# A change to a kernel

A Trainium2 kernel in raw Bass. Each change is traced through the code before it is run; then its result is given, and at the end why.

## The inputs

From the reference program:

~~~python
kernel_name = 'mk_flamingo_gated_d1_seqx_r8_c08eb0'
~~~

The reference program's inputs, by name, type and shape:

~~~text
x: float32 [64, 64, 128]
ctx_512: float32 [64, 64, 64]
g_xattn: float32 [1]
g_ffn: float32 [1]
L0_xattn_Wq: float32 [128, 128]
L0_xattn_bq: float32 [128]
L0_xattn_Wk: float32 [64, 128]
L0_xattn_bk: float32 [128]
L0_xattn_Wv: float32 [64, 128]
L0_xattn_bv: float32 [128]
L0_ffn_Wr: float32 [128, 8]
L0_ffn_br: float32 [8]
L0_ffn_W1: float32 [8, 128, 512]
L0_ffn_W2: float32 [8, 512, 128]
~~~

## The kernel

This version passes the check below. Parts that the changes do not touch are left out, as marked.

~~~python
from contextlib import ExitStack
import concourse.bass as bass
from concourse import mybir
P = 128
F32 = mybir.dt.float32
BF16 = mybir.dt.bfloat16
I32 = mybir.dt.int32
ALU = mybir.AluOpType
ACT = mybir.ActivationFunctionType
AX = mybir.AxisListType
LN_EPS = 1e-5
GT = 4
RING = 6
DEEP = 4
ROUTED = 8
VALUES = ROUTED
MEAN, RSTD, SCALE, TOKEN, ROW = 128, 129, 130, 131, 132
def after(eng, s, g, each=1):
    if g >= 0:
        eng.wait_ge(s, (g + 1) * each)
def attention_moe(nc, x, ctx_in, g_xattn, g_ffn, Wq, bq, Wk, bk, Wv, bv, Wr, br, W1, W2, out):
    B, S, D = x.shape
    KD = ctx_in.shape[2]
    KA = KD + 1
    E, _, F = W1.shape
    WR_AT = 96
    WR_END = WR_AT + E
    QR = P
    XW = E + D
    VW = XW + 1
    N = B * S
    TILES = N // P
    NG = TILES // GT
    FC = F // P
    FFN_TILES = (N + E * (P - 1)) // P
    REGION = N + P
    STAGES = [(NG // 2, 9), (3 * NG // 4, 17), (NG, FFN_TILES)]
    STAGE_TILES = [(0 if s == 0 else STAGES[s - 1][1], t) for s, (_, t) in enumerate(STAGES)]
    STAGE_OF_GROUP = [min(s for s, (groups, _) in enumerate(STAGES) if g < groups) for g in range(NG)]
    STAGE_AT = {groups: s for s, (groups, _) in enumerate(STAGES)}
    BATCHES = [(0, 0, 5), (0, 5, 4), (1, 9, 4), (1, 13, 4), (2, 17, 6), (2, 23, 6), (2, 29, 5), (2, 34, 5)]
    BATCH_AT = {first: i for i, (_, first, _) in enumerate(BATCHES)}
# ... lines 43 to 50 stand in the diff
    assert (E - 1) * REGION // P + 1 < 256
    assert ROW == D + 4 and E == ROUTED and KA <= WR_AT and P - WR_AT == 32
    scratch = nc.dram_tensor("scratch", (E * REGION, ROW), F32, kind="Internal").ap()
    x_tok = x.rearrange("b s d -> (b s) d").rearrange("(t p) d -> p t d", p=P)
    ctx_tok = ctx_in.rearrange("b s d -> (b s) d").rearrange("(t p) d -> p t d", p=P)
    out_tok = out.rearrange("b s d -> (b s) d")
    with ExitStack() as stack:
        def sb(name, shape, dt=F32):
            return stack.enter_context(nc.sbuf_tensor(name, shape, dt))
        def sem(name):
            return stack.enter_context(nc.semaphore(name))
        def bank(name, n=1):
            return stack.enter_context(nc.psum_tensor(name, [P, n, 512], F32))
        x_all = sb("x_all", [P, TILES, XW])
        w1_sb = sb("w1_sb", [P, E * F])
        w2_sb = sb("w2_sb", [P, E * FC * D])
        wq_sb = sb("wq_sb", [P, D])
        wk_sb = sb("wk_sb", [KA, D])
# ... lines 69 to 90 stand in the diff
        rows = sb("rows", [P, TILES, E + ROW])
        row_at = sb("row_at", [P, TILES], I32)
        ctx_sb = [sb(f"ctx_{g}", [P, GT, KA]) for g in range(NG)]
        stats1 = sb("stats1", [P, TILES, 6])
# ... lines 95 to 99 left out
        rowmax = sb("rowmax", [P, GT])
        shifted = [sb(f"shifted_{i}", [P, GT, S]) for i in range(2)]
        probs = [sb(f"probs_{i}", [P, GT, S]) for i in range(2)]
# ... lines 103 to 148 left out
        ones_row = sb("ones_row", [1, P])
# ... lines 150 to 157 left out
        bank_x, bank_q, bank_s, bank_p = (bank("bank_x")[:, 0, :], bank("bank_q")[:, 0, :],
                                          bank("bank_s")[:, 0, :], bank("bank_p")[:, 0, :])
        banks_v, banks_o = bank("banks_v", 2), bank("banks_o", 2)
        s_ps = bank_s[:, 0:GT * S].rearrange("p (t k) -> p t k", t=GT)
        pT_ps = bank_p[:, 0:GT * S].rearrange("p (t k) -> p t k", t=GT)
        l1_ps = bank_q[:, 0:P].rearrange("p (t r) -> p t r", t=GT)
# ... lines 164 to 181 stand in the diff
            sem("expert_w_in"))
        ident_ready, zeroed, ctx_ones, consts_ready, ids_ready, table_consts = (
            sem("ident_ready"), sem("zeroed"), sem("ctx_ones"), sem("consts_ready"), sem("ids_ready"),
            sem("table_consts"))
# ... lines 186 to 193 stand in the diff
            sem("std1_ready"))
        xn_ready, xnT_copied, ctxT_copied, qT_copied, probs_ready, probsT_copied, v_copied, exp_ready = (
            sem("xn_ready"), sem("xnT_copied"), sem("ctxT_copied"), sem("qT_copied"), sem("probs_ready"),
            sem("probsT_copied"), sem("v_copied"), sem("exp_ready"))
        xnT_done, ctxT_done, qT_done, scores_done, probsT_done, v_done, attn_done, routeT_done, prefix_done = (
            sem("xnT_done"), sem("ctxT_done"), sem("qT_done"), sem("scores_done"), sem("probsT_done"),
            sem("v_done"), sem("attn_done"), sem("routeT_done"), sem("prefix_done"))
        max_done, shifted_ready, x_routed, sums_done, x2_ready, bn2, aggregated2, ln2_stats = (
            sem("max_done"), sem("shifted_ready"), sem("x_routed"), sem("sums_done"), sem("x2_ready"),
            sem("bn2"), sem("aggregated2"), sem("ln2_stats"))
        rstd2_ready = sem("rstd2_ready")
        scaled_done, logits_ready, routing, recip_done, onehot_ready, place_done, placed = (
# ... lines 206 to 210 left out
        counts_done, counts_copied, table_step, table_ready = (
# ... lines 212 to 219 left out
        def live(g):
            return 0 <= g < NG
        def x_of(g, t):
            return x_all[:, g * GT + t, E:XW]
        def group(g):
            return slice(g * GT, (g + 1) * GT)
        def column(g, c):
            return rows[:, group(g), E + c:E + c + 1]
        def lead(j):
            return 4 if j < 10 else 3 if j < 20 else 2
# ... lines 230 to 266 stand in the diff
            at_regs = [sp.alloc_register(f"tile{m}") for m in range(RING)]
            def load_tiles(first, n):
                sp.reg_load(at_regs[0:n], tile_at[0:1, first:first + n])
                for u, r in enumerate(at_regs[0:n]):
                    at = sp.snap(r, min_val=0, max_val=E * REGION - P)
                    sp.dma_start(tok[first + u][:], scratch[bass.ds(at, P), :]).then_inc(tok_in[first + u], 16)
            for s in range(len(STAGES)):
                sp.wait_ge(table_ready, s + 1)
                sp.wait_ge(scattered[s], 16 * GT * STAGE_OF_GROUP.count(s))
                if s == LAST_STAGE:
                    sp.wait_ge(guards_written, 16)
                for stage, first, n in BATCHES:
                    if stage == s:
                        load_tiles(first, n)
            sp.wait_ge(tok_out, 16 * FFN_TILES)
# ... lines 282 to 287 stand in the diff
                                    pattern=[[-1, P]], channel_multiplier=1).then_inc(ident_ready, 1)
            nc.gpsimd.memset(ctx_sb[0][:, :, KD:KA], 1.0)
            nc.gpsimd.memset(ctx_sb[1][:, :, KD:KA], 1.0).then_inc(ctx_ones, 1)
            nc.gpsimd.memset(before[:], 0.0)
            nc.gpsimd.memset(wqk_sb[:, KA:WR_AT], 0.0)
# ... lines 293 to 314 stand in the diff
            nc.gpsimd.memset(so_far[0][:], 0.0)
# ... lines 316 to 319 left out
            for g in range(2, NG):
# ... lines 321 to 345 stand in the diff
                    out=scratch, out_offset=bass.IndirectOffsetOnAxis(ap=row_at[:, g * GT + t:g * GT + t + 1], axis=0),
                    in_=rows[:, g * GT + t, E:E + ROW], in_offset=None
                    ).then_inc(scattered[STAGE_OF_GROUP[g]], 16)
            rstd2(0)
            nc.gpsimd.iota(tile_row[:], [[P, MOST]], base=P, channel_multiplier=0,
                           allow_small_or_imprecise_dtypes=True)
            nc.gpsimd.iota(region_of[:], [[REGION, E]], base=0, channel_multiplier=0,
# ... lines 353 to 389 stand in the diff
            w_regs = [act.alloc_register(f"wa{m}") for m in range(RING)]
            w_at = {}
            def experts_of(i):
# ... lines 393 to 395 left out
                for u, r in enumerate(w_regs[0:n]):
                    w_at[first + u] = act.snap(r, min_val=0, max_val=(E - 1) * F)
            def copy_w1(j):
                if j in BATCH_AT:
                    experts_of(BATCH_AT[j])
# ... lines 401 to 407 stand in the diff
                    nc.scalar.activation(xn[g % 3][:, t, :], x_of(g, t), ACT.Identity, bias=mv1[:, at, 3:4],
                                         scale=mv1[:, at, 2:3]).then_inc(xn_ready, 1)
# ... lines 410 to 424 left out
            def copy_v(g):
                act.wait_ge(v_done, g + 1)
                after(act, attn_done, g - 2)
                nc.scalar.copy(values[g % 2][:].rearrange("p (b t) c -> p b t c", b=2), v_ps).then_inc(v_copied, 1)
            def copy_probsT(g):
                act.wait_ge(probsT_done, g + 1)
# ... lines 431 to 439 stand in the diff
                nc.scalar.activation(exp_neg[g % 2][:], logits[:], ACT.Exp, scale=-1.0).then_inc(exp_ready, 1)
            def gelu(j):
                act.wait_ge(h_done, j + 1)
# ... lines 443 to 450 stand in the diff
            copy_qT(0)
            copy_ctxT(1)
            for k in range(NG):
                if k == 0:
                    copy_xnT(1)
                else:
                    if live(k + 2):
                        copy_ctxT(k + 2)
                exp_scores(k)
# ... lines 460 to 506 stand in the diff
                                            ALU.add, ALU.mult).then_inc(xn_ready_dve, 1)
            def transpose_weights():
                dve.wait_ge(wT_ready, 1)
                nc.vector.tensor_copy(wqT_sb[:], wT_ps)
                nc.vector.tensor_copy(wkT_sb[:], wkT_ps).then_inc(wT_copied, 1)
            def fold_weights():
                dve.wait_ge(folded, 1)
                dve.wait_ge(zeroed, 2)
                nc.vector.tensor_copy(wqk_sb[:, 0:KA], wqk_ps)
                nc.vector.tensor_copy(bqk_sb[0:KA, :], bqk_ps).then_inc(folded_copied, 1)
# ... lines 517 to 520 left out
            def scale_weights():
# ... lines 522 to 526 left out
                nc.vector.memset(wvg_sb[KD:KA, XW:VW], 1.0).then_inc(wvg_ones, 1)
# ... lines 528 to 530 left out
            def fold_value_weights():
                dve.wait_ge(wvgr_done, 1)
# ... lines 533 to 538 stand in the diff
                nc.vector.tensor_tensor(shifted[g % 2][:], s_ps, rowmax[:].unsqueeze(2).broadcast_to([P, GT, S]),
                                        ALU.subtract).then_inc(shifted_ready, 1)
# ... lines 541 to 547 stand in the diff
                dve.wait_ge(prefix_done, g + 1)
                nc.vector.tensor_tensor(place_of[:], pf_ps(g), onehot[g % 2][:], ALU.mult).then_inc(place_done, 1)
            def place_rows(g):
                dve.wait_ge(place_done, g + 1)
                with nc.allow_low_precision(reason="whole numbers below 2**24 are exact"):
                    nc.vector.tensor_reduce(row_at[:, group(g)], place_of[:], AX.X, ALU.add).then_inc(placed, 1)
            def scale_logits(g):
                dve.wait_ge(rstd2_ready, g + 1)
                nc.vector.tensor_tensor(scaled[:], rows[:, group(g), 0:E], column(g, RSTD).broadcast_to(wide), ALU.mult
                                        ).then_inc(scaled_done, 1)
            def bias_logits(g):
                dve.wait_ge(scaled_done, g + 1)
                after(dve, exp_ready, g - 1)
                nc.vector.tensor_tensor(logits[:], scaled[:], br_sb[:].unsqueeze(1).broadcast_to(wide), ALU.add
                                        ).then_inc(logits_ready, 1)
# ... lines 563 to 582 stand in the diff
            def bn_aggr2(g, t):
                return nc.vector.bn_aggr(rows[:, g * GT + t, E + MEAN:E + SCALE], stats2[:, t, :])
# ... lines 585 to 600 stand in the diff
                                            ).then_inc(routing, 1)
                if stats:
                    bn_stats2(s, 2)
# ... lines 604 to 606 left out
                if stats:
                    bn_stats2(s, 3).then_inc(bn2, 1)
# ... lines 609 to 644 left out
            def copy_counts(s):
                dve.wait_ge(counts_done, s + 1)
                dve.wait_ge(prefix_done, STAGES[s][0])
                nc.vector.tensor_copy(counts[s][:], cnt_ps[s][0:1, :]).then_inc(counts_copied, 1)
            def count_tiles(s):
                dve.wait_ge(table_consts, 1)
                dve.wait_ge(counts_copied, s + 1)
                wide = counts[s][:].unsqueeze(2).broadcast_to([1, E, TILES])
                if s < LAST_STAGE:
                    link(nc.vector.tensor_tensor(reached[:], wide, multiples[:, :, 1:TILES + 1], ALU.is_ge))
                else:
                    link(nc.vector.tensor_tensor(reached[:], wide, multiples[:, :, 0:TILES], ALU.is_gt))
                link(nc.vector.tensor_reduce(n_tiles[:], reached[:], AX.X, ALU.add))
            def sum_tiles(s):
                link(nc.vector.tensor_tensor(left[:], n_tiles[:], taken[s][:, 0:E], ALU.subtract))
                nc.vector.tensor_tensor(taken_step[:], taken[s][:, 1:E + 1], taken[s][:, 0:E], ALU.subtract)
                link(nc.vector.tensor_tensor_scan(end_tile[:, 1:E + 1], ones_e[:], left[:], 0.0, ALU.mult, ALU.add))
                link(nc.vector.tensor_scalar(region_step[:], taken_step[:], float(P), float(REGION), ALU.mult, ALU.add))
                link(nc.vector.scalar_tensor_tensor(out=row_step[:], in0=left[:], scalar=float(-P), in1=region_step[:],
                                                    op0=ALU.mult, op1=ALU.add))
            def pass_experts(s):
                tiles = STAGE_TILES[s][1] - STAGE_TILES[s][0]
                deep = [1, tiles, E]
                nc.vector.scalar_tensor_tensor(out=first_row[:, 0:tiles], in0=taken[s][:, 0:1].broadcast_to([1, tiles]),
                                               scalar=float(P), in1=tile_row[:, 0:tiles], op0=ALU.mult, op1=ALU.add)
                link(nc.vector.tensor_tensor(passed[:, 0:tiles, :], end_tile[:, 1:E + 1].unsqueeze(1).broadcast_to(deep),
                                             tile_no[:, 0:tiles, :], ALU.is_le))
                link(nc.vector.tensor_tensor(moved[:, 0:tiles, :], passed[:, 0:tiles, :],
                                             row_step[:].unsqueeze(1).broadcast_to(deep), ALU.mult))
# ... lines 674 to 714 left out
            def mask_repeats(j):
                t0 = STAGE_TILES[LAST_STAGE][0]
# ... lines 717 to 728 left out
            def copy_transposed(j):
                if j < FFN_TILES:
                    dve.wait_ge(toknT_done, j + 1)
                    after(dve, h_done, j - DEEP)
                    nc.vector.tensor_copy(toknT[j % DEEP][:], tT_ps).then_inc(toknT_copied, 1)
            def residual2(j):
                dve.wait_ge(y_done, j + 1)
                nc.vector.scalar_tensor_tensor(out=tok[j][:, 0:D], in0=y_ps[j % 2], scalar=tok[j][:, SCALE:TOKEN],
# ... lines 737 to 746 stand in the diff
            fold_value_weights()
            layer_stats1(2)
            dve.wait_ge(consts_ready, 1)
            dve.wait_ge(route_b_in, 16)
# ... lines 751 to 830 stand in the diff
                    copy_transposed(n)
# ... lines 832 to 834 left out
        def _(pe):
            def keep_busy(n, at=warm_ps):
                for _ in range(n):
                    nc.tensor.matmul(at, ident[:], ident[:], start=True, stop=True)
# ... lines 839 to 843 left out
            def transpose_xn(g):
                after(pe, ctxT_copied, min(g, NG - 1))
                for t in range(GT):
                    xn_of(g, t)
                    last = nc.tensor.transpose(bank_x[:, t * P:(t + 1) * P], xn[g % 3][:, t, :], ident[:])
                last.then_inc(xnT_done, 1)
            def transpose_ctx(g):
# ... lines 851 to 853 left out
                for t in range(GT):
                    last = nc.tensor.transpose(bank_x[0:KA, t * P:(t + 1) * P], ctx_sb[g][:, t, :], ident[:])
                last.then_inc(ctxT_done, 1)
            def project(g):
                pe.wait_ge(xnT_copied, g + 1)
                after(pe, qT_copied, g - 1)
                after(pe, x_routed, g - 1)
                nc.tensor.matmul(bank_q[0:QR, :], wqk_sb[:], xnT[g % 2][:], start=True, stop=True).then_inc(qT_done, 1)
# ... lines 862 to 868 stand in the diff
                        last = nc.tensor.matmul(s_ps[b * S:b * S + S, t, :], qT[g % 2][0:KA, cols], ctxT[g % 3][:, cols],
                                                start=True, stop=True)
                last.then_inc(scores_done, 1)
            def project_values(g):
                pe.wait_ge(ctxT_copied, g + 1)
                after(pe, v_copied, g - 1)
                for t in range(GT):
                    last = nc.tensor.matmul(v_ps[:, t // 2, t % 2, :], ctxT[g % 3][:, t * P:(t + 1) * P], wvg_sb[:],
                                            start=True, stop=True)
                last.then_inc(v_done, 1)
            def transpose_probs(g):
# ... lines 880 to 884 left out
                for t in range(GT):
                    for b in range(2):
                        half = slice(b * S, b * S + S)
                        last = nc.tensor.matmul(pT_ps[half, t, :], probs[g % 2][half, t, :], ident[half, half],
# ... lines 889 to 900 left out
            def transpose_route(g):
                pe.wait_ge(qT_copied, g + 1)
                for t in range(GT):
                    last = nc.tensor.transpose(l1_ps[:, t, :], qT[g % 2][WR_AT:QR, t * P:(t + 1) * P],
                                               ident[WR_AT:QR, WR_AT:QR])
                last.then_inc(routeT_done, 1)
            def count_groups(s):
                groups = STAGES[s][0]
                pe.wait_ge(onehot_ready, groups)
                nc.tensor.matmul(cnt_ps[s], ones_b[:], so_far[groups % 2][:], start=True, stop=True
                                 ).then_inc(counts_done, 1)
            def prefix(g):
                pe.wait_ge(onehot_ready, g + 1)
                pf, p = pf_ps(g), g % 2
                nc.tensor.matmul(pf, before[:], onehot[p][:], start=True, stop=False)
                for t in range(GT - 1):
                    nc.tensor.matmul(pf[:, t + 1:GT, :], ones_b[:],
                                     onehot[p][:, t:t + 1, :].broadcast_to([P, GT - 1 - t, E]),
                                     start=False, stop=False)
                nc.tensor.matmul(pf, ones_b[:], region_part[:], start=False, stop=False)
                nc.tensor.matmul(pf, ones_b[:], so_far[p][:].unsqueeze(1).broadcast_to([P, GT, E]),
                                 start=False, stop=True).then_inc(prefix_done, 1)
            pe.wait_ge(ident_ready, 1)
# ... lines 924 to 940 stand in the diff
            pe.wait_ge(wvg_scaled, 1)
            nc.tensor.transpose(wvgT_ps, wvg_sb[:, E:XW], ident[0:KA, 0:KA]).then_inc(wvgT_done, 1)
            keep_busy(4)
# ... lines 944 to 948 left out
            for k in range(NG):
# ... lines 950 to 955 left out
                    transpose_ctx(2)
# ... lines 957 to 962 stand in the diff
                else:
                    keep_busy(4, tT_ps)
# ... lines 965 to 967 left out
                else:
                    keep_busy(2, tT_ps)
                if live(k + 1):
                    transpose_route(k + 1)
# ... lines 972 to 981 stand in the diff
# ... lines 982 to 991 left out
            def up(j):
                if j < FFN_TILES:
# ... lines 994 to 996 left out
                    for c in range(FC):
                        last = nc.tensor.matmul(h_ps[j % DEEP][:, c * P:(c + 1) * P],
                                                w1_now[j % DEEP][:, c * P:(c + 1) * P], toknT[j % DEEP][:],
                                                start=True, stop=True)
                    last.then_inc(h_done, 1)
            def down(j):
                pe.wait_ge(gelu_done, j + 1)
                after(pe, y_added, j - 2)
                for c in range(FC):
# ... lines 1006 to 1034 stand in the diff
                    nc.tensor.matmul(repeats_ps, ones_row[:], repeats[:, 0:STAGE_TILES[LAST_STAGE][1] - STAGE_TILES[LAST_STAGE][0]],
# ... lines 1036 to 1057 left out
~~~

## The check

Each version is built for the chip and then run in the instruction-level simulator with its race detector on. The run must end, and the outputs must be finite and agree with the reference within bounds. A version can fail by a data race, a semaphore race, a deadlock, NaN or inf, wrong values, a read of memory that it has not written, or a refusal by the build. The simulator fills memory that was never written with NaN and refuses most reads of bytes that still belong to an earlier tile.

## Change 1, to the kernel above

~~~diff
--- before.py
+++ after.py
@@ -43,8 +43,7 @@
     BATCH_MIDDLE = {first + n // 2: i for i, (_, first, n) in enumerate(BATCHES)}
     LAST_STAGE = len(STAGES) - 1
     MOST = max(t1 - t0 for t0, t1 in STAGE_TILES)
-    STATS1 = [(0, 1), (1, 2), (2, 3), (3, 4)] + [(g, g + 2) for g in range(4, NG, 2)]
-    RANGE_OF = [max(i for i, (g0, _) in enumerate(STATS1) if g0 <= g) for g in range(NG)]
+    BIASED = NG - 3
     assert all(groups * GT * P - E * (P - 1) > (t - 1) * P for groups, t in STAGES[:-1])
     assert sum(n for _, _, n in BATCHES) == FFN_TILES and max(n for _, _, n in BATCHES) <= RING
     assert D == P and S == 64 and KD == 64 and GT * P == 512 and NG == 8 and F == 512
@@ -69,22 +68,22 @@
         wv_sb = sb("wv_sb", [KA, D])
         wvg_sb = sb("wvg_sb", [KA, VW])
         wvgT_sb = sb("wvgT_sb", [P, KA])
-        bq_col = sb("bq_col", [P, 1])
+        bq_row = sb("bq_row", [1, P])
         wr_sb = sb("wr_sb", [P, E])
         br_sb = sb("br_sb", [P, E])
-        gates = sb("gates", [P, 2])
+        gates = sb("gates", [1, 2])
         tanh_gates = sb("tanh_gates", [P, 2])
         gelu_table = sb("gelu_table", [P, 2])
         ident = sb("ident", [P, P])
         before = sb("before", [P, P], BF16)
         ones_b = sb("ones_b", [P, P], BF16)
-        minus_half = sb("minus_half", [P, 2 * GT])
+        minus_half = sb("minus_half", [P, GT])
         averaging = sb("averaging", [P, P])
         region_part = sb("region_part", [P, GT, E], BF16)
         region_of = sb("region_of", [1, E])
         first_wins = sb("first_wins", [P, GT, E])
         wqT_sb = sb("wqT_sb", [P, D])
-        wkT_sb = sb("wkT_sb", [P, KA])
+        wkT_sb = sb("wkT_sb", [P, KA + 1])
         wqk_sb = sb("wqk_sb", [P, QR])
         bqk_sb = sb("bqk_sb", [QR, 1])
         mv1 = sb("mv1", [P, TILES, 5])
@@ -164,18 +163,19 @@
         v_ps = banks_v[:, :, 0:2 * VW].rearrange("p b (t c) -> p b t c", c=VW)
         o_ps = banks_o[:, :, 0:2 * VW].rearrange("p b (t c) -> p b t c", c=VW)
         cnt_ps = [bank_p[:, 2 * P + 32:2 * P + 32 + E], bank_p[:, 2 * P + 40:2 * P + 40 + E], bank_s[:, 64:64 + E]]
-        wT_ps, wkT_ps = bank_p[:, 0:D], bank_p[:, D:D + KA]
+        wT_ps, wkT_ps, bq_ps = bank_p[:, 0:D], bank_p[:, D:D + KA + 1], bank_p[:, D + KA:D + KA + 1]
+        gates_ps = banks_v[:, 1, 0:2]
         wqk_ps, bqk_ps, wr_mean_ps = banks_v[:, 0, 0:KA], banks_v[0:KA, 0, KA:KA + 1], banks_o[:, 0, 0:E]
         wvgT_ps, wvgr_ps = banks_o[:, 1, 0:KA], banks_o[0:KA, 1, P:P + E]
         warm_ps = bank_s[:, 0:P]
         repeats_ps = bank_s[:, 0:STAGE_TILES[LAST_STAGE][1] - STAGE_TILES[LAST_STAGE][0]]
         tT_ps = bank_x[:, 0:P]
-        h_ps = [bank_q, bank_p, banks_v[:, 0, :], banks_v[:, 1, :]]
+        h_ps = [bank_q, banks_v[:, 0, :], banks_v[:, 1, :], bank_p]
         y_ps = [banks_o[:, 0, 0:D], banks_o[:, 1, 0:D]]
         def pf_ps(g):
             at = bank_p[:, 2 * P:2 * P + GT * E] if g < NG - 2 else bank_s[:, GT * E:2 * GT * E]
             return at.rearrange("p (t e) -> p t e", t=GT)
-        x_in = [sem(f"x_in{i}") for i in range(len(STATS1))]
+        x_in = [sem(f"x_in{g}") for g in range(NG)]
         ctx_in_sem = [sem(f"ctx_in{g}") for g in range(NG)]
         fold_w_in, gates_in, value_w_in, route_w_in, route_b_in, expert_w_in = (
             sem("fold_w_in"), sem("gates_in"), sem("value_w_in"), sem("route_w_in"), sem("route_b_in"),
@@ -186,8 +186,9 @@
         gates_ready, wvg_scaled, wvg_ones, wvgT_done, wvgT_copied, wvgr_done, wvgr_copied = (
             sem("gates_ready"), sem("wvg_scaled"), sem("wvg_ones"), sem("wvgT_done"), sem("wvgT_copied"),
             sem("wvgr_done"), sem("wvgr_copied"))
-        wT_ready, wT_copied, folded, folded_copied, wr_mean_done = (
-            sem("wT_ready"), sem("wT_copied"), sem("folded"), sem("folded_copied"), sem("wr_mean_done"))
+        wT_ready, wT_copied, folded, folded_copied, wr_mean_done, gates_spread = (
+            sem("wT_ready"), sem("wT_copied"), sem("folded"), sem("folded_copied"), sem("wr_mean_done"),
+            sem("gates_spread"))
         mean_negated, xn_ready_dve = sem("mean_negated"), sem("xn_ready_dve")
         bn1, aggregated1, ln1_stats, rstd1_ready, norm1_ready, std1_ready = (
             sem("bn1"), sem("aggregated1"), sem("ln1_stats"), sem("rstd1_ready"), sem("norm1_ready"),
@@ -230,37 +231,20 @@
         block = stack.enter_context(nc.Block())
         @block.sync
         def _(sp):
-            def load_x(i):
-                g0, g1 = STATS1[i]
-                sp.dma_start(x_all[:, g0 * GT:g1 * GT, E:XW], x_tok[:, g0 * GT:g1 * GT, :]).then_inc(x_in[i], 16)
+            def load_x(g):
+                sp.dma_start(x_all[:, group(g), E:XW], x_tok[:, group(g), :]).then_inc(x_in[g], 16)
             def load_ctx(g):
                 sp.dma_start(ctx_sb[g][:, :, 0:KD], ctx_tok[:, group(g), :]).then_inc(ctx_in_sem[g], 16)
-            def load_expert(e):
-                sp.dma_start(w1_sb[:, e * F:(e + 1) * F], W1.rearrange("e p f -> p e f")[:, e, :]
-                             ).then_inc(expert_w_in, 16)
-                sp.dma_start(w2_sb[:, e * F:(e + 1) * F].rearrange("p (c d) -> p c d", d=D),
-                             W2.rearrange("e (c p) d -> p (e c) d", p=P)[:, e * FC:(e + 1) * FC, :]
-                             ).then_inc(expert_w_in, 16)
             load_x(0)
             sp.dma_start(wq_sb[:], Wq).then_inc(fold_w_in, 16)
             load_ctx(0)
-            load_x(1)
-            sp.dma_start(gates[:, 0:1], g_xattn.partition_broadcast(P)).then_inc(gates_in, 16)
-            sp.dma_start(gates[:, 1:2], g_ffn.partition_broadcast(P)).then_inc(gates_in, 16)
-            sp.dma_start(wr_sb[:], Wr).then_inc(route_w_in, 16)
-            load_ctx(1)
-            load_x(2)
-            load_ctx(2)
-            load_x(3)
-            load_ctx(3)
-            load_x(4)
-            load_ctx(4)
-            load_ctx(5)
-            load_x(5)
-            load_ctx(6)
-            load_ctx(7)
-            for e in range(E):
-                load_expert(e)
+            for g in range(1, NG):
+                load_x(g)
+                load_ctx(g)
+            sp.dma_start(w1_sb[:].rearrange("p (e f) -> p e f", f=F), W1.rearrange("e p f -> p e f")
+                         ).then_inc(expert_w_in, 16)
+            sp.dma_start(w2_sb[:].rearrange("p (c d) -> p c d", d=D), W2.rearrange("e (c p) d -> p (e c) d", p=P)
+                         ).then_inc(expert_w_in, 16)
             sp.wait_ge(pads_ready, 1)
             sp.dma_start(scratch.rearrange("(e r) c -> r e c", r=REGION)[0:P, :, :],
                          pad_rows[:].unsqueeze(1).broadcast_to([P, E, ROW])).then_inc(guards_written, 16)
@@ -282,6 +266,7 @@
         @block.gpsimd
         def _(pool):
             nc.gpsimd.memset(minus_half[:], -0.5)
+            nc.gpsimd.memset(ones_row[:], 1.0)
             nc.gpsimd.memset(ident[:], 0.0).then_inc(zeroed, 1)
             pool.wait_ge(zeroed, 1)
             nc.gpsimd.affine_select(out=ident[:], in_=ident[:], compare_op=ALU.not_equal, fill=1.0, base=0,
@@ -293,22 +278,16 @@
             nc.gpsimd.memset(wqk_sb[:, WR_END:QR], 0.0)
             nc.gpsimd.memset(bqk_sb[:], 0.0)
             nc.gpsimd.memset(averaging[:], 1.0 / D).then_inc(zeroed, 1)
-            def rstd1(i):
-                g0, g1 = STATS1[i]
-                mean, var, rstd, shift, std = (mv1[:, g0 * GT:g1 * GT, c:c + 1] for c in range(5))
-                pool.wait_ge(ln1_stats, i + 1)
-                nc.gpsimd.tensor_tensor(rstd, var, minus_half[:, 0:(g1 - g0) * GT].unsqueeze(2), ALU.pow
-                                        ).then_inc(rstd1_ready, 1)
-            def norm1(i):
-                g0, g1 = STATS1[i]
-                mean, var, rstd, shift, std = (mv1[:, g0 * GT:g1 * GT, c:c + 1] for c in range(5))
-                pool.wait_ge(rstd1_ready, i + 1)
-                pool.wait_ge(mean_negated, i + 1)
+            def rstd1(g):
+                mean, var, rstd, shift, std = (mv1[:, group(g), c:c + 1] for c in range(5))
+                pool.wait_ge(ln1_stats, g + 1)
+                nc.gpsimd.tensor_tensor(rstd, var, minus_half[:].unsqueeze(2), ALU.pow).then_inc(rstd1_ready, 1)
+                pool.wait_ge(rstd1_ready, g + 1)
+                pool.wait_ge(mean_negated, g + 1)
                 nc.gpsimd.tensor_tensor(shift, mean, rstd, ALU.mult).then_inc(norm1_ready, 1)
                 nc.gpsimd.tensor_tensor(std, var, rstd, ALU.mult).then_inc(std1_ready, 1)
             nc.gpsimd.memset(ones_b[:], 1.0)
             rstd1(0)
-            norm1(0)
             pool.wait_ge(zeroed, 2)
             nc.gpsimd.affine_select(out=before[:], in_=before[:], compare_op=ALU.is_ge, fill=1.0, base=0,
                                     pattern=[[-1, P]], channel_multiplier=1)
@@ -321,25 +300,21 @@
                 last = nc.gpsimd.memset(ctx_sb[g][:, :, KD:KA], 1.0)
             last.then_inc(ctx_ones, 1)
             rstd1(1)
-            norm1(1)
             nc.gpsimd.iota(rows[:, :, E + TOKEN:E + ROW].bitcast(I32), [[P, TILES]], base=0, channel_multiplier=1
                            ).then_inc(ids_ready, 1)
             rstd1(2)
-            norm1(2)
             nc.gpsimd.memset(pad_rows[:, 0:TOKEN], 0.0)
             nc.gpsimd.iota(pad_rows[:, TOKEN:ROW].bitcast(I32), [[0, 1]], base=N,
                            channel_multiplier=0).then_inc(pads_ready, 1)
             rstd1(3)
-            norm1(3)
+            rstd1(4)
             nc.gpsimd.iota(multiples[:], [[0, E], [P, TILES + 1]], base=0, channel_multiplier=0,
                            allow_small_or_imprecise_dtypes=True)
-            rstd1(4)
-            norm1(4)
             nc.gpsimd.iota(tile_no[:], [[1, MOST], [0, E]], base=0, channel_multiplier=0,
                            allow_small_or_imprecise_dtypes=True)
             def rstd2(g):
                 pool.wait_ge(ln2_stats, g + 1)
-                nc.gpsimd.tensor_tensor(column(g, RSTD), column(g, RSTD), minus_half[:, 0:GT].unsqueeze(2), ALU.pow
+                nc.gpsimd.tensor_tensor(column(g, RSTD), column(g, RSTD), minus_half[:].unsqueeze(2), ALU.pow
                                         ).then_inc(rstd2_ready, 1)
             def scatter_rows(g, t):
                 nc.gpsimd.indirect_dma_start(
@@ -353,37 +328,52 @@
                            allow_small_or_imprecise_dtypes=True)
             nc.gpsimd.memset(end_tile[:, 0:1], 0.0)
             nc.gpsimd.memset(last_at[:, E:E + 1], 0.0)
-            nc.gpsimd.memset(ones_row[:], 1.0)
             nc.gpsimd.iota(row_no[:], [[0, 1]], base=0, channel_multiplier=1, allow_small_or_imprecise_dtypes=True)
             nc.gpsimd.memset(taken[0][:], 0.0)
             for s in range(1, len(STAGES)):
                 nc.gpsimd.memset(taken[s][:, E:E + 1], 0.0)
             nc.gpsimd.memset(ones_e[:], 1.0).then_inc(table_consts, 1)
             rstd1(5)
-            norm1(5)
+            rstd1(6)
             rstd2(1)
-            pool.wait_ge(ids_ready, 1)
-            for g in range(NG):
-                pool.wait_ge(rstd2_ready, g + 1)
-                pool.wait_ge(placed, g + 1)
-                scatter_rows(g, 0)
-                scatter_rows(g, 1)
-                if live(g + 2):
-                    rstd2(g + 2)
-                scatter_rows(g, 2)
-                scatter_rows(g, 3)
-            for j in range(FFN_TILES):
+            rstd1(7)
+            def scatter_tile(j):
                 pool.wait_ge(y_added, j + 1)
                 t0 = STAGE_TILES[LAST_STAGE][0]
                 at = tok[j][:, TOKEN:ROW].bitcast(I32) if j < t0 else token_at[:, j - t0:j - t0 + 1]
                 nc.gpsimd.indirect_dma_start(
                     out=out_tok, out_offset=bass.IndirectOffsetOnAxis(ap=at, axis=0),
                     in_=tok[j][:, 0:D], in_offset=None, bounds_check=N - 1, oob_is_err=False).then_inc(tok_out, 16)
+            pool.wait_ge(ids_ready, 1)
+            for g in range(NG - 2):
+                pool.wait_ge(rstd2_ready, g + 1)
+                pool.wait_ge(placed, g + 1)
+                scatter_rows(g, 0)
+                scatter_rows(g, 1)
+                scatter_rows(g, 2)
+                rstd2(g + 2)
+                scatter_rows(g, 3)
+            pool.wait_ge(rstd2_ready, NG)
+            pool.wait_ge(placed, NG - 1)
+            scatter_rows(NG - 2, 0)
+            for t in range(1, GT):
+                scatter_rows(NG - 2, t)
+                scatter_tile(t - 1)
+            scatter_tile(GT - 1)
+            pool.wait_ge(placed, NG)
+            for t in range(GT):
+                scatter_rows(NG - 1, t)
+                scatter_tile(GT + t)
+            for j in range(2 * GT, FFN_TILES):
+                scatter_tile(j)
         @block.scalar
         def _(act):
             act.dma_start(wk_sb[0:KD, :], Wk).then_inc(fold_w_in, 16)
             act.dma_start(wk_sb[KD:KA, :], bk.rearrange("(a d) -> a d", a=1)).then_inc(fold_w_in, 16)
-            act.dma_start(bq_col[:], bq.rearrange("(d a) -> d a", a=1)).then_inc(fold_w_in, 16)
+            act.dma_start(bq_row[:], bq.rearrange("(a d) -> a d", a=1)).then_inc(fold_w_in, 16)
+            act.dma_start(wr_sb[:], Wr).then_inc(route_w_in, 16)
+            act.dma_start(gates[:, 0:1], g_xattn.rearrange("(a d) -> a d", a=1)).then_inc(gates_in, 16)
+            act.dma_start(gates[:, 1:2], g_ffn.rearrange("(a d) -> a d", a=1)).then_inc(gates_in, 16)
             act.dma_start(wv_sb[0:KD, :], Wv).then_inc(value_w_in, 16)
             act.dma_start(wv_sb[KD:KA, :], bv.rearrange("(a d) -> a d", a=1)).then_inc(value_w_in, 16)
             act.dma_start(br_sb[:], br.partition_broadcast(P)).then_inc(route_b_in, 16)
@@ -401,7 +391,7 @@
                 after(act, h_done, j - DEEP)
                 nc.scalar.copy(w1_now[j % DEEP][:], w1_sb[:, bass.ds(w_at[j], F)]).then_inc(w1_copied, 1)
             def normalise1(g, t0=0, t1=GT):
-                act.wait_ge(norm1_ready, RANGE_OF[g] + 1)
+                act.wait_ge(norm1_ready, g + 1)
                 after(act, xnT_done, g - 3)
                 for t in range(t0, t1):
                     at = g * GT + t
@@ -431,9 +421,16 @@
                 after(act, attn_done, g - 2)
                 nc.scalar.copy(probsT[g % 2][:], pT_ps).then_inc(probsT_copied, 1)
             def exp_scores(g):
-                act.wait_ge(shifted_ready, g + 1)
                 after(act, probsT_done, g - 2)
-                nc.scalar.activation(probs[g % 2][:], shifted[g % 2][:], ACT.Exp).then_inc(probs_ready, 1)
+                if g < BIASED:
+                    act.wait_ge(shifted_ready, g + 1)
+                    nc.scalar.activation(probs[g % 2][:], shifted[g % 2][:], ACT.Exp).then_inc(probs_ready, 1)
+                else:
+                    act.wait_ge(max_done, g + 1)
+                    for t in range(GT):
+                        last = nc.scalar.activation(probs[g % 2][:, t, :], s_ps[:, t, :], ACT.Exp,
+                                                    bias=rowmax[:, t:t + 1])
+                    last.then_inc(probs_ready, 1)
             def exp_logits(g):
                 act.wait_ge(logits_ready, g + 1)
                 after(act, onehot_ready, g - 2)
@@ -443,8 +440,8 @@
                 after(act, y_done, j - DEEP)
                 nc.scalar.activation(hT[j % DEEP][:], h_ps[j % DEEP], ACT.Gelu).then_inc(gelu_done, 1)
             copy_ctxT(0)
-            act.wait_ge(gates_in, 32)
-            nc.scalar.activation(tanh_gates[:], gates[:], ACT.Tanh).then_inc(gates_ready, 1)
+            act.wait_ge(gates_spread, 1)
+            nc.scalar.activation(tanh_gates[:], gates_ps, ACT.Tanh).then_inc(gates_ready, 1)
             copy_xnT(0)
             act.wait_ge(folded_copied, 2)
             normalise1(1, 0, 1)
@@ -460,47 +457,46 @@
                 copy_v(k)
                 if k == 0:
                     copy_ctxT(2)
-                if live(k - 2):
-                    exp_logits(k - 2)
                 if live(k + 1):
                     copy_qT(k + 1)
                 copy_probsT(k)
+                if live(k - 2):
+                    exp_logits(k - 2)
                 if live(k + 2):
                     copy_xnT(k + 2)
                 if live(k + 3):
                     normalise1(k + 3)
-            act.wait_ge(expert_w_in, 16 * 2 * E)
-            for j in range(DEEP):
-                copy_w1(j)
+            act.wait_ge(expert_w_in, 16 * 2)
+            copy_w1(0)
+            copy_w1(1)
+            exp_logits(NG - 2)
             nc.scalar.activation(gelu_table[:], tanh_gates[:], ACT.Gelu)
+            copy_w1(2)
+            copy_w1(3)
             for j in range(FFN_TILES):
-                if j == 3:
-                    exp_logits(NG - 2)
+                if j == 4:
                     exp_logits(NG - 1)
                 gelu(j)
                 if j + DEEP < FFN_TILES:
                     copy_w1(j + DEEP)
         @block.vector
         def _(dve):
-            def begin_stats1(i, t0, t1):
-                dve.wait_ge(x_in[i], 16)
-                for t in range(t0, t1):
-                    last = nc.vector.bn_stats(stats1[:, t, :], x_of(0, t))
-                return last
-            def layer_stats1(i, begun=0):
-                g0, g1 = STATS1[i]
-                begin_stats1(i, g0 * GT + begun, g1 * GT).then_inc(bn1, 1)
-                dve.wait_ge(bn1, i + 1)
-                for t in range(g0 * GT, g1 * GT):
+            def layer_stats1(g):
+                dve.wait_ge(x_in[g], 16)
+                for t in range(g * GT, (g + 1) * GT):
+                    last = nc.vector.bn_stats(stats1[:, t, :], x_all[:, t, E:XW])
+                last.then_inc(bn1, 1)
+                dve.wait_ge(bn1, g + 1)
+                for t in range(g * GT, (g + 1) * GT):
                     last = nc.vector.bn_aggr(mv1[:, t, 0:2], stats1[:, t, :])
                 last.then_inc(aggregated1, 1)
-                dve.wait_ge(aggregated1, i + 1)
-                mean, var = (mv1[:, g0 * GT:g1 * GT, c:c + 1] for c in range(2))
+                dve.wait_ge(aggregated1, g + 1)
+                mean, var = (mv1[:, group(g), c:c + 1] for c in range(2))
+                nc.vector.tensor_scalar(var, var, LN_EPS, None, ALU.add).then_inc(ln1_stats, 1)
                 nc.vector.tensor_scalar(mean, mean, -1.0, None, ALU.mult).then_inc(mean_negated, 1)
-                nc.vector.tensor_scalar(var, var, LN_EPS, None, ALU.add).then_inc(ln1_stats, 1)
             def normalise(g, t0, t1):
-                dve.wait_ge(mean_negated, RANGE_OF[g] + 1)
-                dve.wait_ge(rstd1_ready, RANGE_OF[g] + 1)
+                dve.wait_ge(mean_negated, g + 1)
+                dve.wait_ge(rstd1_ready, g + 1)
                 for t in range(t0, t1):
                     at = g * GT + t
                     nc.vector.tensor_scalar(xn[g % 3][:, t, :], x_of(g, t), mv1[:, at, 0:1], mv1[:, at, 2:3],
@@ -533,6 +529,10 @@
                 nc.vector.tensor_copy(wvg_sb[:, 0:E], wvgr_ps).then_inc(wvgr_copied, 1)
             def softmax_shift(g):
                 dve.wait_ge(scores_done, g + 1)
+                if g >= BIASED:
+                    after(dve, probs_ready, g - 1)
+                    nc.vector.tensor_reduce(rowmax[:], s_ps, AX.X, ALU.max, negate=True).then_inc(max_done, 1)
+                    return
                 nc.vector.tensor_reduce(rowmax[:], s_ps, AX.X, ALU.max).then_inc(max_done, 1)
                 dve.wait_ge(max_done, g + 1)
                 after(dve, probs_ready, g - 2)
@@ -541,7 +541,7 @@
             wide = [P, GT, E]
             def route_x(g):
                 dve.wait_ge(routeT_done, g + 1)
-                dve.wait_ge(std1_ready, RANGE_OF[g] + 1)
+                dve.wait_ge(std1_ready, g + 1)
                 nc.vector.tensor_tensor(x_all[:, group(g), 0:E], l1_ps[:, :, 0:E], mv1[:, group(g), 4:5].broadcast_to(wide),
                                         ALU.mult).then_inc(x_routed, 1)
             def place_of_group(g):
@@ -563,20 +563,16 @@
             def sums(g):
                 dve.wait_ge(attn_done, g + 1)
                 nc.vector.reciprocal(inv_sum[:], o_ps[:, :, :, XW:VW]).then_inc(sums_done, 1)
-                dve.wait_ge(x_routed, g + 1)
-                dve.wait_ge(sums_done, g + 1)
             def residual(g, t):
                 at = g * GT + t
                 return nc.vector.scalar_tensor_tensor(
                     out=rows[:, at, 0:XW], in0=o_ps[:, t // 2, t % 2, 0:XW], scalar=inv_sum[:, t // 2, t % 2, :],
                     in1=x_all[:, at, :], op0=ALU.mult, op1=ALU.add)
-            def residual_first(g):
-                sums(g)
-                residual(g, 0)
-                residual(g, 1)
-            def residual_second(g):
-                residual(g, 2)
-                residual(g, 3).then_inc(x2_ready, 1)
+            def sums_ready(g):
+                dve.wait_ge(x_routed, g + 1)
+                dve.wait_ge(sums_done, g + 1)
+            def residual_last(g):
+                residual(g, GT - 1).then_inc(x2_ready, 1)
                 dve.wait_ge(x2_ready, g + 1)
             def bn_stats2(g, t):
                 return nc.vector.bn_stats(stats2[:, t, :], rows[:, g * GT + t, E:XW])
@@ -585,16 +581,14 @@
             def choose_and_stats(c, s):
                 chooses, stats = live(c), live(s)
                 done = c * ROUTING
+                if stats:
+                    bn_stats2(s, 0)
+                    bn_stats2(s, 1)
                 if chooses:
                     dve.wait_ge(exp_ready, c + 1)
                     nc.vector.tensor_scalar(one_plus[:], exp_neg[c % 2][:], 1.0, None, ALU.add).then_inc(routing, 1)
-                if stats:
-                    bn_stats2(s, 0)
-                if chooses:
                     dve.wait_ge(routing, done + 1)
                     nc.vector.tensor_reduce(least[:], one_plus[:], AX.X, ALU.min).then_inc(routing, 1)
-                if stats:
-                    bn_stats2(s, 1)
                 if chooses:
                     dve.wait_ge(routing, done + 2)
                     nc.vector.tensor_tensor(is_max[:], one_plus[:], least[:].broadcast_to(wide), ALU.is_equal
@@ -737,10 +731,9 @@
                                                in1=tok[j][:, 0:D], op0=ALU.mult, op1=ALU.add).then_inc(y_added, 1)
             layer_stats1(0)
             transpose_weights()
-            begin_stats1(1, GT, GT + 2)
             normalise(0, 0, GT)
             fold_weights()
-            layer_stats1(1, 2)
+            layer_stats1(1)
             scale_weights()
             normalise(1, 1, GT)
             transpose_value_weights()
@@ -751,80 +744,97 @@
             for k in range(NG):
                 route_x(k)
                 if live(k - 1):
-                    residual_first(k - 1)
+                    sums(k - 1)
                 softmax_shift(k)
-                if live(k - 2):
-                    scale_logits(k - 2)
                 if live(k - 3):
                     place_of_group(k - 3)
-                if live(k - 2):
-                    bias_logits(k - 2)
+                if live(k - 1):
+                    sums_ready(k - 1)
+                    residual(k - 1, 0)
                 if live(k - 3):
                     place_rows(k - 3)
                 if k - 2 in STAGE_AT:
                     copy_counts(STAGE_AT[k - 2])
                 if live(k - 1):
-                    residual_second(k - 1)
+                    residual(k - 1, 1)
+                if live(k - 2):
+                    scale_logits(k - 2)
+                if live(k - 1):
+                    residual(k - 1, 2)
+                if live(k - 2):
+                    bias_logits(k - 2)
+                if live(k - 1):
+                    residual_last(k - 1)
+                if k == NG - 1:
+                    sum_tiles(0)
+                    pass_experts(0)
+                    place_tiles(0)
                 if k == 0:
                     normalise(2, 0, GT)
-                if k < 3:
-                    layer_stats1(k + 3)
+                    layer_stats1(3)
+                    layer_stats1(4)
                 choose_and_stats(k - 2, k - 1)
-                if k - 2 in STAGE_AT:
-                    count_tiles(STAGE_AT[k - 2])
-                    sum_tiles(STAGE_AT[k - 2])
-                    pass_experts(STAGE_AT[k - 2])
-                    place_tiles(STAGE_AT[k - 2])
+                if k == 1:
+                    layer_stats1(5)
+                    layer_stats1(6)
+                if k == 2:
+                    layer_stats1(7)
+                if k == NG - 2:
+                    count_tiles(0)
+            sums(NG - 1)
+            sums_ready(NG - 1)
+            residual(NG - 1, 0)
+            residual(NG - 1, 1)
+            place_of_group(NG - 3)
+            scale_logits(NG - 2)
+            residual(NG - 1, 2)
+            place_rows(NG - 3)
+            bias_logits(NG - 2)
+            copy_counts(1)
+            residual_last(NG - 1)
             normalise_tile(0)
             normalise_tile(1)
-            residual_first(NG - 1)
+            choose_and_stats(-1, NG - 1)
             copy_transposed(0)
-            residual_second(NG - 1)
-            scale_logits(NG - 2)
-            place_of_group(NG - 3)
-            copy_counts(1)
-            bias_logits(NG - 2)
-            place_rows(NG - 3)
             copy_transposed(1)
             normalise_tile(2)
-            choose_and_stats(-1, NG - 1)
+            choose_and_stats(NG - 2, -1)
             copy_transposed(2)
             normalise_tile(3)
             take_tiles(0)
             copy_transposed(3)
             normalise_tile(4)
             count_tiles(1)
-            sum_tiles(1)
             copy_transposed(4)
             normalise_tile(5)
             normalise_tile(6)
+            sum_tiles(1)
+            place_of_group(NG - 2)
             pass_experts(1)
+            place_rows(NG - 2)
             place_tiles(1)
-            scale_logits(NG - 1)
-            bias_logits(NG - 1)
             for j in range(FFN_TILES):
                 residual2(j)
                 if j == 0:
-                    choose_and_stats(NG - 2, -1)
+                    scale_logits(NG - 1)
+                    bias_logits(NG - 1)
+                if j == 1:
                     take_tiles(1)
-                if j == 1:
+                if j == 2:
                     choose_and_stats(NG - 1, -1)
-                if j == 2:
-                    place_of_group(NG - 2)
-                    place_rows(NG - 2)
-                if j == 3:
+                if j == 4:
                     copy_counts(2)
                     place_of_group(NG - 1)
                     place_rows(NG - 1)
-                if j == 4:
+                if j == 5:
                     count_tiles(2)
-                if j == 5:
+                if j == 6:
                     sum_tiles(2)
-                if j == 6:
+                if j == 7:
                     pass_experts(2)
-                if j == 7:
+                if j == 8:
                     find_last_rows()
-                if j == 8:
+                if j == 9:
                     place_tiles(2)
                     shift_last_tiles()
                 for n in range(j + lead(j) + 1, j + 1 + lead(j + 1) + 1):
@@ -862,7 +872,10 @@
             def scores(g):
                 pe.wait_ge(qT_copied, g + 1)
                 pe.wait_ge(ctxT_copied, g + 1)
-                after(pe, shifted_ready, g - 1)
+                if g <= BIASED:
+                    after(pe, shifted_ready, g - 1)
+                else:
+                    after(pe, probs_ready, g - 1)
                 for t in range(GT):
                     for b in range(2):
                         cols = slice(t * P + b * S, t * P + b * S + S)
@@ -924,17 +937,19 @@
             keep_busy(6)
             pe.wait_ge(fold_w_in, 16 * 4)
             nc.tensor.transpose(wT_ps, wq_sb[:], ident[:])
-            nc.tensor.transpose(wkT_ps, wk_sb[:], ident[0:KA, 0:KA]).then_inc(wT_ready, 1)
+            nc.tensor.transpose(wkT_ps[:, 0:KA], wk_sb[:], ident[0:KA, 0:KA])
+            pe.wait_ge(zeroed, 2)
+            nc.tensor.matmul(bq_ps, bq_row[:], ones_row[:, 0:1], start=True, stop=True).then_inc(wT_ready, 1)
             transpose_ctx(0)
-            pe.wait_ge(zeroed, 2)
+            pe.wait_ge(wT_copied, 1)
+            nc.tensor.matmul(wqk_ps, wqT_sb[:], wkT_sb[:, 0:KA], start=True, stop=True)
+            nc.tensor.matmul(bqk_ps, wkT_sb[:, 0:KA], wkT_sb[:, KA:KA + 1], start=True, stop=True).then_inc(folded, 1)
             pe.wait_ge(route_w_in, 16)
             nc.tensor.matmul(wr_mean_ps, averaging[:], wr_sb[:], start=True, stop=True).then_inc(wr_mean_done, 1)
-            pe.wait_ge(wT_copied, 1)
-            nc.tensor.matmul(wqk_ps, wqT_sb[:], wkT_sb[:], start=True, stop=True)
-            nc.tensor.matmul(bqk_ps, wkT_sb[:], bq_col[:], start=True, stop=True).then_inc(folded, 1)
-            keep_busy(3)
+            pe.wait_ge(gates_in, 32)
+            nc.tensor.matmul(gates_ps, ones_row[:], gates[:], start=True, stop=True).then_inc(gates_spread, 1)
             transpose_xn(0)
-            keep_busy(5)
+            keep_busy(2)
             pe.wait_ge(folded_copied, 2)
             project(0)
             transpose_ctx(1)
@@ -957,6 +972,10 @@
                 else:
                     if live(k + 2):
                         transpose_ctx(k + 2)
+                    if k - 2 in STAGE_AT:
+                        count_groups(STAGE_AT[k - 2])
+                    if live(k - 3):
+                        prefix(k - 3)
                     project_values(k)
                 if live(k + 1):
                     project(k + 1)
@@ -972,10 +991,8 @@
                 else:
                     keep_busy(2, tT_ps)
                 attend(k)
-                if live(k - 2):
-                    prefix(k - 2)
-                if k - 1 in STAGE_AT:
-                    count_groups(STAGE_AT[k - 1])
+            count_groups(1)
+            prefix(NG - 3)
             w_regs = [[pe.alloc_register(f"w{k}_{m}") for m in range(RING)] for k in range(2)]
             w_at = {}
             def experts_of(i):
@@ -1006,29 +1023,28 @@
                     last = nc.tensor.matmul(y_ps[j % 2], hT[j % DEEP][:, c * P:(c + 1) * P],
                                             w2_sb[:, bass.ds(w_at[j] + c * D, D)], start=(c == 0), stop=(c == FC - 1))
                 last.then_inc(y_done, 1)
-            pe.wait_ge(expert_w_in, 16 * 2 * E)
+            pe.wait_ge(expert_w_in, 16 * 2)
             experts_of(0)
             transpose_tile(0)
             transpose_tile(1)
             up(0)
             transpose_tile(2)
-            pe.wait_ge(placed, NG - 2)
-            pe.wait_ge(counts_copied, 2)
             up(1)
             transpose_tile(3)
             up(2)
             transpose_tile(4)
+            pe.wait_ge(placed, NG - 2)
+            pe.wait_ge(counts_copied, 2)
             up(3)
+            prefix(NG - 2)
             for j in range(FFN_TILES):
                 if j in BATCH_MIDDLE and BATCH_MIDDLE[j] + 1 < len(BATCHES):
                     experts_of(BATCH_MIDDLE[j] + 1)
                 down(j)
-                if j == 2:
-                    prefix(NG - 2)
                 if j == 3:
                     pe.wait_ge(placed, NG - 1)
+                    count_groups(LAST_STAGE)
                     prefix(NG - 1)
-                    count_groups(LAST_STAGE)
                 if j == STAGE_TILES[LAST_STAGE][0] - 4:
                     pe.wait_ge(repeats_ready, 1)
                     pe.wait_ge(placed, NG)
~~~

### Trace

1. Hunks in order.
- STATS1 and RANGE_OF go; BIASED = 5 arrives.
- `bq_row` [1,P], `gates` [1,2], `minus_half` [P,4], `wkT_sb` [P,66] change shape.
- `bq_ps` is bank_p column 193, `gates_ps` is banks_v bank 1 columns 0:2, and `h_ps` is permuted so that bank_p is slot 3. `x_in` has 8 semaphores, and `gates_spread` is new.
- SP loads x per group and experts in two DMAs. The small loads move to ACT.
- Pool: early `ones_row`, `rstd1` absorbs `norm1`, and scatters of `scratch` and `out` interleave.
- ACT: biased exp for g >= 5, gates read from PSUM, `exp_logits` moved.
- DVE: statistics per group, negated max, residual split, table work and placement moved.
- PE: `scores` wait, weight folding, `prefix`/`count_groups` moved.

2. Bias fold. `nc.tensor.matmul(bq_ps, bq_row[:], ones_row[:, 0:1]...)` contracts over K=1 and gives [128,1]. `wkT_ps` covers columns 128:194; the transpose fills 65 and the matmul the last, so the [P,66] copy reads only written cells. The start flag clears bits, not data, as the Trainium skill's PSUM page says. `ones_row` is set before `ident`, and PE passes `zeroed` >= 2, carried by the later `averaging` memset. `bqk_ps` is [128,65].T @ [128,1] = [65,1]. `fold_w_in` gets wq, wk, bk, bq: 64 = 16 * 4.

3. Gates. `ones_row` [1,128] with `gates` [1,2] gives [128,2]; `gates_in` reaches 32 from two DMAs. ACT waits on `gates_spread`. Could `project_values(0)` overwrite bank 1 during the tanh? PE first waits on `wvg_scaled`, whose producer needs the gates; part of `scale_weights` is left out, but it depends on `tanh_gates`. At that time DVE reads wqk in banks_v bank 0, a different bank.

4. LayerNorm 1. DVE posts `ln1_stats`, then `mean_negated`, once per group. Pool runs rstd1 in order 0,1,2,3,4, rstd2(0), 5,6, rstd2(1), 7. rstd2(0) needs stats of group 0 at DVE k=1; DVE reaches them before `layer_stats1(5)` and does not need rstd1(5) yet. rstd2(1) needs `ln2_stats` 2 at k=2, with `choose_and_stats(0,1)` fed by exp_logits(0), which needs rstd2(0) only. `normalise1(4)` at ACT k=1 needs `norm1_ready` 5, given by rstd1(4) after DVE k=0. `normalise1(5)` needs 6, available after k=1. No cycle. `pool.wait_ge(rstd1_ready, g + 1)` fences the Pool's own read.

5. Biased softmax. Is `shifted_ready` short? It is incremented for g=0..4 only. `scores(5)` waits for 5, and `scores(6)` and `scores(7)` wait on `probs_ready` 6 and 7. ACT waits for `shifted_ready` only for g < 5. `max_done` is incremented once per g on both paths. rowmax for g=5 is rewritten after `probs_ready` 5, for g=6 after 6, so ACT's bias reads of g-1 are finished. PE does not rewrite bank_s before `probs_ready`. DVE finishes its reduce before ACT starts on the bank, through `max_done`. The bias is a [P,1] fp32 operand, legal on ScalarE. `negate=True` is taken to yield -max, so exp(s - max) results; the Trainium skill does not say.

6. PE loop counts. In the else branch prefix(k-3) runs for k=3..7, groups 0..4, then 5 after the loop, 6 after up(3), 7 at j=3: eight. DVE places 0..4 in the loop, then 5, 6, 7. At k=6 PE does count_groups(0), then prefix(3), and DVE `copy_counts(0)` waits `counts_done` 1 and `prefix_done` 4: met. so_far[0] read by count 0 is next written by choose(5) at k=7, after place_of_group(4) has waited on prefix_done 5. count_groups(1) precedes prefix(5), and choose(6) follows place_of_group(5).

7. Could attend(k) and DVE lock? DVE at k does softmax_shift(k), then place_of_group(k-3), then the residuals. PE issues prefix(k-3) before `project_values(k)` and attend(k). prefix(k-3) needs onehot k-2, chosen at DVE k-1 from exp_logits(k-3) at ACT k-1. All point backward. scale_logits(k-2) uses rstd2 issued at Pool g=k-4, gated by `placed` k-3, posted at DVE k-1.

8. bank_p. Does transpose_probs(k) meet DVE's read of pf(k-3) or counts? The opening lines of `transpose_probs` are left out; the old version had the same DVE read position relative to this transpose, but that alone does not close it. The deciding wait is unseen. If it is on `place_done` or `counts_copied` of k-3, the new prefix position still serves it before the transpose, without a cycle.

9. The `h_ps` permutation. up(0) uses bank_q, up(1) and up(2) banks_v, last read by copy_v(7), which attend needs. up(3) takes bank_p; before it stand `pe.wait_ge(placed, NG - 2)` and `pe.wait_ge(counts_copied, 2)`, so pf(5) and counts 1 are consumed. That is why these waits could move down.

10. Tail. choose(6) on DVE needs exp_logits(6), on ACT after copy_w1(1); its logits are ready beforehand. PE prefix(6) then gets onehot 7, and place_of_group(6) passes. choose(7) at DVE j=2 needs exp_logits(7), placed before gelu(4): that follows gelu(3) and copy_w1(7), needing h_done 4, all issued before PE's loop. logits 8 come at DVE j=0, with rstd2(7) issued at Pool g=5. PE at j=3 waits `placed` 7, counts with onehot 8, then prefix(7). `copy_counts(2)` at j=4 waits `prefix_done` 8. The count comes first and the five-part prefix group stays unbroken, so no start flag cuts it. The pf(7) overwrite of pf(6) is closed by `placed` 7.

11. Tables. count 0 at k=6, sum/pass/place 0 at k=7, take 0, count 1, sum 1, pass 1, place 1, take 1 at j=1, count 2 at j=5: the single buffers are used in unbroken stage order. `counts` is per stage. `table_ready` 1 arrives in k=7 and feeds batches 0 and 1 before tile 0 is needed.

12. Pool scatters. Output tiles 0,1,2, then 3, then 4..7, then 8..38: 39 increments. scatter_rows(7,3) sits behind `y_added` 7; residual2(6) needs only tiles below 17, from stages 0 and 1. scattered[1] (groups 4,5) completes in the first loop. Stage 2 loads wait for all eight row scatters of groups 6,7. No cycle.

13. Expert loads: two DMAs give 32, and both waiters use `16 * 2`. Shapes match [P,8,512] and [P,32,128]. Logits for group 7 are rewritten after `exp_ready` 7; exp_neg[1] is guarded by onehot 6.

14. Weighing: no certain fault appears. The riskiest new access is ACT reading `s_ps` and single-buffered `rowmax`, closed by `after(pe, probs_ready, g - 1)` and `after(dve, probs_ready, g - 1)`. The remaining doubt is a PSUM bank overlap in bank_p behind unseen waits. The forecast is a pass.

Verdict before the run: it passes the check (chance of passing: 82 in 100).

### Result

The version passed the check. It also gave the right result on a Trainium2 chip.

## Why change 1 passed

A near version failed with a data race:

~~~text
RaceCondition: Single-core race (core 0)
READ(minus_half) without proper synchronization with prior op WRITE(minus_half) which is Pool instruction #6, but this READ is only synchronized with Pool instructions through #5.
Prior Instruction I-365 :  PL Memset out=[dt.float32@minus_half_set:[[4, 128], [1, 4]]] mode=Const constant=3204448256 
Current Instruction I-380 :  PL TensorTensor wait:S[ln1_stats]>=1 out=[dt.float32@mv1_set+2:[[160, 128], [5, 4]]] in=[dt.float32@mv1_set+1:[[160, 128], [5, 4]], dt.float32@minus_half_set:[[4, 128], [1, 4]]] op=AluOpType.pow  update:S[rstd1_ready]++1
~~~

From that version to this one:

~~~diff
--- before.py
+++ after.py
@@ -266,7 +266,7 @@
         @block.gpsimd
         def _(pool):
-            nc.gpsimd.memset(ident[:], 0.0).then_inc(zeroed, 1)
             nc.gpsimd.memset(minus_half[:], -0.5)
             nc.gpsimd.memset(ones_row[:], 1.0)
+            nc.gpsimd.memset(ident[:], 0.0).then_inc(zeroed, 1)
             pool.wait_ge(zeroed, 1)
             nc.gpsimd.affine_select(out=ident[:], in_=ident[:], compare_op=ALU.not_equal, fill=1.0, base=0,
~~~

One place it could break is `rstd1(0)`: a Pool `tensor_tensor` that reads `minus_half`, which Pool itself filled by memset. Its only printed wait on another engine, `ln1_stats`, comes from DVE, which has waited on `x_in` and nothing from Pool. It stands before `pool.wait_ge(zeroed, 2)`. So the only wait that can cover the memset is `pool.wait_ge(zeroed, 1)`.

In the passing version the memsets of `minus_half` and `ones_row` precede the `ident` memset that carries `.then_inc(zeroed, 1)`, so the wait covers all three. In the near version the `ident` memset comes first. The message then says that the write is Pool instruction #6 while the read is synchronized only through #5; #5 is likely the `ident` memset.

The deciding rule, that a wait on the increment of a Pool compute instruction covers Pool's compute instructions up to that one and none after it, comes from the message. The GPSIMD page adds that completion does not hold back the next Pool instruction. Here write and read both start at partition 0, so each core reads its own partitions; harm from the near version on a chip is not run and doubtful.

`ones_row` is read by PE after `pe.wait_ge(zeroed, 2)`, whose second increment, on the `averaging` memset, follows it in both versions.

The trace in hindsight. The forecast was right. No step decided the `minus_half` ordering: step 1 only lists its new shape, and step 4 checks "the Pool's own read" of `rstd`, not of `minus_half`. Step 2 does close `ones_row`, and steps 5 to 7 and 9 to 12 close the softmax, stage and scatter orders; step 8 leaves bank_p open.

Step 10 is false in "five-part prefix group": `prefix` issues 1 + 3 + 1 + 1 = 6 matmuls, since `range(GT - 1)` gives three. The conclusion about start flags stands.

Step 8 rested on the left-out opening of `transpose_probs`, step 3 partly on left-out lines of `scale_weights`, and step 5 guessed the meaning of `negate=True`. The pass settles these doubts for the simulator, and the right chip result agrees for the values.

To carry over. When memsets are added or reordered around one that carries a semaphore increment, check for each later Pool reader that the memset it needs stands at or before a Pool compute increment that some earlier wait of Pool covers, or that an explicit drain of Pool stands between them.
